# A change to a kernel

A Trainium2 kernel in raw Bass. Each change is traced through the code before it is run; then its result is given, and at the end why.

## The inputs

From the reference program:

~~~python
kernel_name = 'mk_macaron_d2_jaxref_r8_e247c4'
~~~

The reference program's inputs, by name, type and shape:

~~~text
L0_attn_x: float32 [4, 1024, 128]
L0_attn_router_w: float32 [128, 4]
L0_attn_in_w: float32 [4, 128, 772]
L0_attn_conv_w: float32 [4, 512, 4]
L0_attn_conv_b: float32 [4, 512]
L0_attn_dt_bias: float32 [4, 4]
L0_attn_A_log: float32 [4, 4]
L0_attn_D_skip: float32 [4, 4]
L0_attn_norm_w: float32 [4, 256]
L0_attn_out_w: float32 [4, 256, 128]
L0_ffn_w1s: float32 [128, 512]
L0_ffn_w2s: float32 [128, 512]
L0_ffn_w3s: float32 [512, 128]
L0_ffn_W1: float32 [8, 128, 512]
L0_ffn_W2: float32 [8, 128, 512]
L0_ffn_W3: float32 [8, 512, 128]
L0_ffn_Wg: float32 [128, 8]
L1_attn_w_q: float32 [16, 128]
L1_attn_b_q: float32 [16]
L1_attn_w_k: float32 [16, 128]
L1_attn_b_k: float32 [16]
L1_ffn_W1: float32 [8, 128, 512]
L1_ffn_b1: float32 [8, 512]
L1_ffn_W2: float32 [8, 512, 128]
L1_ffn_b2: float32 [8, 128]
L1_ffn_Wg: float32 [128, 8]
L1_ffn_bg: float32 [8]
~~~

## The kernel

This version passes the check below. Parts that the changes do not touch are left out, as marked.

~~~python
import numpy as np
import concourse.bass as bass
from concourse import mybir
from contextlib import ExitStack
F32 = mybir.dt.float32
BF16 = mybir.dt.bfloat16
I32 = mybir.dt.int32
U32 = mybir.dt.uint32
ALU = mybir.AluOpType
ACT = mybir.ActivationFunctionType
AX = mybir.AxisListType
ds = bass.ds
STAGES = ("ffn0", "mamba", "ffn0", "ffn1", "attn", "ffn1")
P = 128
D = 128
BATCH, SEQ = 4, 1024
TOK = BATCH * SEQ
NT = TOK // P
# ... lines 19 to 24 left out
ME, MH = 4, 4
ZW, CW = 256, 512
HD = ZW // MH
MEH = ME * MH
NM = ME + MEH
# ... lines 30 to 32 left out
class Signal:
    def __init__(self, nc, ctx, name, unit=1, lead=LEAD):
        self.sem = ctx.enter_context(nc.semaphore(name))
        self.unit = unit
        self.base = self.lead = lead * unit
    def at(self, n):
        return n * self.unit + self.base
    def close(self, total):
        self.base += total * self.unit
# ... lines 42 to 67 left out
def bcast(ap, axis, n):
    shape = list(ap.shape)
    return ap.unsqueeze(axis).to_broadcast(shape[:axis] + [n] + shape[axis:])
# ... lines 71 to 120 left out
def normalised(k, back, router, nr, loads, keep_rows):
# ... lines 122 to 132 left out
    rows = k.xn_rows.rearrange("(p t) d -> p t d", t=NT)
    ps_t, ps_r = k.ps[:, 0:2, :], k.ps[:, 2:4, :]
    k.start()
    with nc.Block() as block:
# ... lines 137 to 173 left out
        def _(sp):
# ... lines 175 to 177 left out
            if keep_rows:
                for g in range(NG):
                    sp.wait_ge(xn_ready.sem, xn_ready.at(g + 1))
                    sp.dma_start(rows[:, g * GRP:(g + 1) * GRP, :], xn[:, g * GRP:(g + 1) * GRP, :]).then_inc(stored.sem, 16)
# ... lines 182 to 238 left out
def take_back(k, dve, g, top, back, returned):
    if not top:
        return
    V = k.nc.vector
# ... lines 243 to 249 left out
    for c in range(top):
        for j in range(GRP):
            t = g * GRP + j
            xt = k.x[:, t * D:(t + 1) * D]
            ins = V.scalar_tensor_tensor(xt, back[:, g, c, j, :], k.gate[:, c, t:t + 1], xt, ALU.mult, ALU.add)
# ... lines 255 to 266 left out
def route(k, top, slots, alone):
# ... lines 268 to 278 left out
    V = nc.vector
    k.start()
    with nc.Block() as block:
        @block.vector
        def _(dve):
            do = Chain(dve, own)
            logit, eq, sel = L3, r3[4], [r3[0], r3[1]]
            for c in range(top):
                do(V.tensor_reduce(k.best[:, c, :], logit, AX.X, ALU.max))
                do(V.tensor_tensor(eq, logit, bcast(k.best[:, c, :], 2, NE), ALU.is_equal))
                do(V.tensor_tensor(eq, eq, bcast(k.falling[:, :], 1, NT), ALU.mult))
                do(V.tensor_reduce(k.small[:, 0:NT], eq, AX.X, ALU.max))
                do(V.tensor_tensor(sel[c], eq, bcast(k.small[:, 0:NT], 2, NE), ALU.is_equal))
                if c + 1 < top:
                    do(V.scalar_tensor_tensor(r3[3], sel[c], -1e30, L3, ALU.mult, ALU.add))
# ... lines 294 to 317 left out
            do(V.tensor_tensor(e3[3], e3[2], bcast(k.e8[:, 2, :], 2, NT), ALU.add))
# ... lines 319 to 326 left out
            do(V.tensor_scalar(k.erow[:, 0:slots], k.iota[:, 0:slots], k.e8[:, 1, 1:2], None, ALU.is_ge))
            for e in range(2, NE):
                do(V.scalar_tensor_tensor(k.erow[:, 0:slots], k.iota[:, 0:slots], k.e8[:, 1, e:e + 1],
                                          k.erow[:, 0:slots], ALU.is_ge, ALU.add))
# ... lines 331 to 368 left out
    V = k.nc.vector
# ... lines 370 to 379 left out
    V, table, own = k.nc.vector, k.ps[:, 6, 0:2 * slots], k.place_own
    do = Chain(dve, own)
# ... lines 382 to 396 left out
def open_table(k, slots):
    k.nc.tensor.matmul(k.ps[:, 6, 0:2 * slots], k.ones_bf[:, :], k.zeros_bf[:, 0:2 * slots], start=True,
                       stop=False, skip_group_check=True)
def place_tensor(k, pe, n, r, slots):
    pe.wait_ge(k.onehot.sem, k.onehot.at(n + 1))
    for j in range(GRP):
        ins = k.nc.tensor.matmul(k.ps[:, 6, 0:2 * slots], k.oh_lane[:, r, j, :], k.oh_slot[:, r, j, 0:2 * slots],
                                 start=False, stop=False, skip_group_check=True)
# ... lines 405 to 410 left out
    h1, h2, py = k.ps[:, 0:2, :], k.ps[:, 2:4, :], k.ps[:, 4:6, :]
# ... lines 412 to 471 left out
def experts(k, top, slots):
# ... lines 473 to 480 left out
    ps_t, py = k.ps[:, 0:2, 0:P], k.ps[:, 6:8, 0:D]
# ... lines 482 to 496 left out
    with nc.Block() as block:
# ... lines 498 to 556 left out
        def _(act):
# ... lines 558 to 560 left out
            def rows(s, q, n):
# ... lines 562 to 575 left out
            def step(at, expert):
                if at(0) and top == 2:
                    weights(*at(0), expert(0))
                if at(0):
                    rows(*at(0))
# ... lines 581 to 587 left out
        def _(dve):
# ... lines 589 to 597 left out
            def bias(s, q, n, e):
                dve.wait_ge(up_done.sem, up_done.at(s + 1))
                V.tensor_tensor(k.hb[:, q, :].rearrange("p (b t) -> p b t", b=FB),
                                h1[:, q, :].rearrange("p (b t) -> p b t", b=FB),
                                bcast(k.b1[:, ds(e * FB, FB)], 2, P), ALU.add).then_inc(biased.sem, 1)
# ... lines 603 to 647 left out
def attend(k, w):
# ... lines 649 to 654 left out
    scored, masked, maxed, expd, turned, pt_ready, mixed, added = (
        k.counter(f"attn_{n}") for n in ("scored", "masked", "max_ready", "exp_done", "probs_turned",
                                        "probsT_ready", "mixed", "added"))
    own = k.counter("attn_vector_step")
    with ExitStack() as stack:
        S = k.scope(stack)
# ... lines 661 to 665 left out
        keep, fill = S("keep", [P, P]), S("fill", [P, P])
# ... lines 667 to 675 left out
        with nc.Block() as block:
            @block.gpsimd
            def _(pool):
                nc.gpsimd.affine_select(out=keep[:, :], in_=k.ones[:, :], compare_op=ALU.is_ge, fill=0.0, base=0,
                                        pattern=[[-1, P]], channel_multiplier=1).then_inc(w_turned.sem, 1)
                pool.wait_ge(w_turned.sem, w_turned.at(1))
                nc.gpsimd.tensor_scalar(fill[:, :], keep[:, :], -1.0, 10000.0 / SCALE, ALU.add, ALU.mult
# ... lines 683 to 705 left out
        with nc.Block() as block:
# ... lines 707 to 732 left out
                    pe.wait_ge(pt_ready.sem, pt_ready.at(n))
                    for c in range(q + 1):
                        ins = nc.tensor.transpose(ps_t[:, c * P:(c + 1) * P], probs[:, r, c * P:(c + 1) * P], k.ident[:, :])
                    ins.then_inc(turned.sem, 1)
                def mix(b, q):
                    n, r = b * QB + q, q % 2
                    pe.wait_ge(pt_ready.sem, pt_ready.at(n + 1))
                    pe.wait_ge(added.sem, added.at(n - 1))
                    for c in range(q + 1):
                        ins = nc.tensor.matmul(ps_o[:, r, :], pT[:, r, c * P:(c + 1) * P],
                                               v[:, ds(b * QB + c, 1), :].rearrange("p a d -> p (a d)"),
                                               start=(c == 0), stop=(c == q))
                    ins.then_inc(mixed.sem, 1)
                def step(at):
                    for stage, d in ((score, 0), (mix, -2), (turn, -1)):
                        if at(d):
                            stage(*at(d))
                weave(pe, BATCH, QB, 1, 2, step)
            @block.scalar
            def _(act):
                def exponential(b, q):
                    n, r, width = b * QB + q, q % 2, (q + 1) * P
                    act.wait_ge(maxed.sem, maxed.at(n + 1))
                    act.wait_ge(turned.sem, turned.at(n - 1))
                    act.wait_ge(added.sem, added.at(n - 1))
                    nc.scalar.activation(probs[:, r, 0:width], ps_s[r][:, 0:width], ACT.Exp, scale=SCALE,
                                         bias=nmax[:, r:r + 1], accum_out=total[:, r:r + 1]).then_inc(expd.sem, 1)
                def copy(b, q):
                    n, r, width = b * QB + q, q % 2, (q + 1) * P
                    act.wait_ge(turned.sem, turned.at(n + 1))
                    act.wait_ge(mixed.sem, mixed.at(n - 1))
                    nc.scalar.copy(pT[:, r, 0:width], ps_t[:, 0:width]).then_inc(pt_ready.sem, 1)
                def step(at):
                    for stage, d in ((exponential, 0), (copy, -1)):
                        if at(d):
                            stage(*at(d))
                weave(act, BATCH, QB, 1, 2, step)
            @block.vector
            def _(dve):
                V = nc.vector
                def maximum(b, q):
                    n, r = b * QB + q, q % 2
                    last = ps_s[r][:, q * P:(q + 1) * P]
                    dve.wait_ge(scored.sem, scored.at(n + 1))
                    V.tensor_tensor(last, last, keep[:, :], ALU.mult).then_inc(own.sem, 1)
                    dve.wait_ge(own.sem, own.at(n * 3 + 1))
                    V.tensor_tensor(last, last, fill[:, :], ALU.add).then_inc(own.sem, 1)
                    dve.wait_ge(own.sem, own.at(n * 3 + 2))
                    V.tensor_reduce(top[:, r:r + 1], ps_s[r][:, 0:(q + 1) * P], AX.X, ALU.max).then_inc(own.sem, 1)
                    dve.wait_ge(own.sem, own.at(n * 3 + 3))
                    dve.wait_ge(expd.sem, expd.at(n - 1))
                    V.tensor_scalar(nmax[:, r:r + 1], top[:, r:r + 1], -SCALE, None, ALU.mult).then_inc(maxed.sem, 1)
                def add(b, q):
                    n, r = b * QB + q, q % 2
                    dve.wait_ge(mixed.sem, mixed.at(n + 1))
                    V.reciprocal(inv[:, r:r + 1], total[:, r:r + 1]).then_inc(masked.sem, 1)
                    dve.wait_ge(masked.sem, masked.at(n + 1))
                    xt = k.x[:, ds(n * D, D)]
                    V.scalar_tensor_tensor(xt, ps_o[:, r, :], inv[:, r:r + 1], xt, ALU.mult, ALU.add
                                           ).then_inc(added.sem, 1)
                def step(at):
                    for stage, d in ((maximum, 0), (add, -2)):
                        if at(d):
                            stage(*at(d))
                weave(dve, BATCH, QB, 1, 2, step)
        n = BATCH * QB
        for s in (scored, masked, maxed, expd, turned, pt_ready, mixed, added, q_ready):
            s.close(n)
        own.close(3 * n)
        w_turned.close(2)
        w_ready.close(2)
        projected.close(2 * NG)
        qk_ready.close(2 * NG)
def mamba(k, w):
    nc = k.nc
    with ExitStack() as stack:
        S = k.scope(stack)
        m = Weights()
        m.win, m.wout, m.nw = S("win", [P, ME, ZW + CW + MH]), S("wout", [P, ME, 2, D]), S("nw", [P, ME * 2])
        m.cw, m.cb = S("cw", [P, ME * 4, TAPS]), S("cb", [P, ME * 4])
# ... lines 813 to 819 stand in the diff
        m.rows = S("rows", [P, NT * P], BF16)
        in_w = w["L0_attn_in_w"]
        loads = [
            (m.win[:, :, :], in_w.rearrange("e d n -> d e n")),
            (m.wout[:, :].rearrange("p e b d -> p (e b) d"), w["L0_attn_out_w"].rearrange("e (b p) d -> p (e b) d", p=P)),
            (m.nw[:, :], w["L0_attn_norm_w"].rearrange("e (b p) -> p (e b)", p=P)),
            (m.cw[:, :, :], w["L0_attn_conv_w"].rearrange("e (b p) k -> p (e b) k", p=P)),
            (m.cb[:, :], w["L0_attn_conv_b"].rearrange("e (b p) -> p (e b)", p=P)),
            (m.dtb[:, :], w["L0_attn_dt_bias"].rearrange("e h -> (e h)").unsqueeze(0).to_broadcast([P, MEH])),
            (m.aneg[:, :], w["L0_attn_A_log"].rearrange("e h -> (e h)").unsqueeze(0).to_broadcast([P, MEH])),
        ]
        by_side = w["L0_attn_D_skip"].rearrange("e (b s) -> s (e b)", s=2)
        for side in range(2):
            loads.append((m.dsk[side * HD:(side + 1) * HD, :], by_side[side].unsqueeze(0).to_broadcast([HD, ME * 2])))
        prepare(k, k.mw[:, :], NM, loads, False)
        with ExitStack() as inner:
            mamba_scalars(k, m, k.scope(inner))
        with ExitStack() as inner:
            mamba_units(k, m, k.scope(inner))
class Weights:
    pass
def mamba_scalars(k, m, S):
    nc = k.nc
    N = NT * MEH
    v, av, u, dt, z0 = (S(n, [P, N]) for n in ("v", "av", "u", "dt", "z0"))
    q = m.q
    mx, sm, parts = S("mx", [P, NT]), S("sm", [P, NT]), S("parts", [P, NT, P], BF16)
    parts_ready, rows_turned, rows_copied = (k.counter(f"scalars_{n}") for n in ("parts_ready", "rows_turned", "rows_copied"))
    consts, own, to_act, acted, a_ready, summed = (
        k.counter(f"scalars_{n}") for n in ("constants", "vector_step", "to_scalar", "scalar_step", "a_ready", "summed"))
    lg = k.logits[:, 0:NT * NM].rearrange("p (t n) -> p t n", n=NM)
    by_head = lambda t: t[:, :].rearrange("p (t n) -> p t n", n=MEH)
    ps_acs, ps_tot = k.ps[:, 0, :], k.ps[:, 1, :]
    k.start()
    with nc.Block() as block:
        @block.gpsimd
        def _(pool):
            G = nc.gpsimd
            do = Chain(pool, consts)
# ... lines 859 to 867 stand in the diff
                do(G.affine_select(out=m.pickA[:, :, :], in_=m.pickA[:, :, :], compare_op=ALU.not_equal, fill=1.0,
                                   base=-MEH * part, pattern=[[-1, MEH], [0, P]], channel_multiplier=1))
                pq = m.pickQ[:, :, :].rearrange("p e (h l) -> p e h l", h=MH)
                do(G.affine_select(out=pq, in_=pq, compare_op=ALU.not_equal, fill=1.0, base=-MEH * (3 + part),
                                   pattern=[[-MH, ME], [-1, MH], [0, P]], channel_multiplier=1))
        @block.vector
        def _(dve):
            V = nc.vector
            do = Chain(dve, own)
            def on_scalar(step):
                dve.sem_inc(to_act.sem, 1)
                dve.wait_ge(acted.sem, acted.at(step))
            rout = m.rout[:, :].rearrange("p (t e) -> p t e", e=ME)
            do(V.memset(parts[:, :, :], 0.0))
            do(V.tensor_reduce(mx[:, :], lg[:, :, 0:ME], AX.X, ALU.max))
            do(V.tensor_tensor(rout, lg[:, :, 0:ME], bcast(mx[:, :], 2, ME), ALU.subtract))
            do(V.tensor_tensor(by_head(v), lg[:, :, ME:NM], bcast(m.dtb[:, :], 1, NT), ALU.add))
            do(V.scalar_tensor_tensor(av[:, :], v[:, :], -1.0, v[:, :], ALU.mult, ALU.max))
            on_scalar(3)
            do(V.tensor_reduce(sm[:, :], rout, AX.X, ALU.add))
            do(V.reciprocal(sm[:, :], sm[:, :]))
            do(V.tensor_tensor(rout, rout, bcast(sm[:, :], 2, ME), ALU.mult))
            do(V.tensor_scalar(av[:, :], u[:, :], 1.0, None, ALU.add))
            on_scalar(4)
            do(V.tensor_scalar(av[:, :], av[:, :], -1.0, None, ALU.add))
            do(V.tensor_scalar(z0[:, :], av[:, :], 0.0, None, ALU.is_equal))
            do(V.tensor_add(av[:, :], av[:, :], z0[:, :]))
            do(V.reciprocal(av[:, :], av[:, :]))
            do(V.tensor_mul(dt[:, :], dt[:, :], av[:, :]))
            do(V.tensor_add(dt[:, :], dt[:, :], z0[:, :]))
            do(V.tensor_mul(dt[:, :], dt[:, :], u[:, :]))
            do(V.scalar_tensor_tensor(dt[:, :], v[:, :], 0.0, dt[:, :], ALU.max, ALU.add))
            do(V.tensor_scalar(u[:, :], dt[:, :], 1e-19, None, ALU.max))
            V.scalar_tensor_tensor(by_head(v), by_head(dt), -1.0, bcast(m.aneg[:, :], 1, NT), ALU.mult, ALU.mult
                                   ).then_inc(a_ready.sem, 1)
            on_scalar(5)
            dve.wait_ge(summed.sem, summed.at(1))
            acs = dt
            do(V.tensor_copy(acs[:, :], ps_acs))
            do(V.tensor_sub(q[:, :], q[:, :], acs[:, :]))
            do(V.tensor_tensor(av[:, :], q[:, :], ps_tot, ALU.add))
            on_scalar(8)
            for t in (m.ea, m.cd):
                first = t[:, :].rearrange("p (b c n) -> p b c n", b=BATCH, n=MEH)[:, :, 0, :]
                do(V.memset(first, 0.0))
            for src, first in ((acs, 0), (q, 3)):
                for part in range(3):
                    out = parts[:, :, (first + part) * MEH:(first + part + 1) * MEH]
                    do(V.tensor_copy(out, by_head(src)))
                    if part < 2:
                        do(V.tensor_tensor(by_head(src), by_head(src), out, ALU.subtract))
            dve.sem_inc(parts_ready.sem, 1)
            do(V.tensor_scalar(m.cw[:, :, :], m.cw[:, :, :], 0.5, None, ALU.mult))
            do(V.tensor_scalar(m.cb[:, :], m.cb[:, :], 0.5, None, ALU.mult))
            do(V.tensor_scalar(m.rout[:, :], m.rout[:, :], 0.5, None, ALU.mult))
            for e in range(ME):
                for b in range(2):
                    do(V.tensor_scalar(m.wout[:, e, b, :], m.wout[:, e, b, :], m.nw[:, e * 2 + b:e * 2 + b + 1],
                                       None, ALU.mult))
# ... lines 927 to 933 stand in the diff
            act.wait_ge(to_act.sem, to_act.at(1))
            do(nc.scalar.activation(m.rout[:, :], m.rout[:, :], ACT.Exp))
            do(nc.scalar.activation(u[:, :], av[:, :], ACT.Exp, scale=-1.0))
            do(nc.scalar.activation(m.aneg[:, :], m.aneg[:, :], ACT.Exp))
            act.wait_ge(to_act.sem, to_act.at(2))
            do(nc.scalar.activation(dt[:, :], av[:, :], ACT.Ln))
            act.wait_ge(to_act.sem, to_act.at(3))
            do(nc.scalar.activation(q[:, :], u[:, :], ACT.Ln))
            act.wait_ge(to_act.sem, to_act.at(4))
            do(nc.scalar.activation(m.wst[:, :], av[:, :], ACT.Exp))
            do(nc.scalar.activation(m.ea[:, :], dt[:, :], ACT.Exp))
            do(nc.scalar.activation(m.cd[:, :], ps_tot, ACT.Exp))
            with act.Fori(0, NG // 2) as i:
                for r in range(2):
                    g = i * 2 + r
                    act.wait_ge(rows_turned.sem, rows_turned.at(g + 1))
                    nc.scalar.copy(m.rows[:, ds(g * GRP * P, GRP * P)], k.ps[:, 2 + r, :]).then_inc(rows_copied.sem, 1)
            act.wait_ge(rows_copied.sem, rows_copied.at(NG))
        @block.tensor
        def _(pe):
            pe.wait_ge(consts.sem, consts.at(1))
            pe.wait_ge(a_ready.sem, a_ready.at(1))
            nc.tensor.matmul(ps_acs, m.tri[:, :], v[:, :], start=True, stop=True)
            nc.tensor.matmul(ps_tot, k.ones[:, :], v[:, :], start=True, stop=True).then_inc(summed.sem, 1)
            pe.wait_ge(consts.sem, consts.at(2))
            pe.wait_ge(parts_ready.sem, parts_ready.at(1))
            with pe.Fori(0, NG // 2) as i:
                for r in range(2):
                    g = i * 2 + r
                    pe.wait_ge(rows_copied.sem, rows_copied.at(g - 1))
                    k.settle(pe)
                    for j in range(GRP):
                        ins = nc.tensor.matmul(k.ps[:, 2 + r, j * P:(j + 1) * P],
                                               parts[:, ds(g * GRP + j, 1), :].rearrange("p a n -> p (a n)"),
                                               m.identb[:, :], start=True, stop=True)
                    ins.then_inc(rows_turned.sem, 1)
    parts_ready.close(1)
# ... lines 971 to 977 stand in the diff
    summed.close(1)
def mamba_units(k, m, S):
    nc = k.nc
    NJ = SEQ // P
    NP = BATCH * ME
    NU, NB = NP * NJ, CW // P
# ... lines 984 to 998 stand in the diff
    gown, init = k.counter("batch_gain_step"), k.counter("group_init")
    piece = k.ps[:, 0:2, :].rearrange("p b n -> p (b n)")
    bankZ, bankX, bankL, bankY, bankS, bankYT = (k.ps[:, i, :] for i in range(2, 8))
    bankCB, bankO = bankX[:, 3 * P:4 * P], bankYT[:, ZW:ZW + D]
    heads = lambda t: t.rearrange("p (h d) -> p h d", h=MH)
    third = k.xn[:, :, :].rearrange("p (b j) d -> p b (j d)", b=NB)
    def channels(pas, blk):
        return third[:, blk, :] if pas % 3 == 2 else xbc[:, pas % 3, blk, :]
    def inc(ins, sig):
        ins.then_inc(sig.sem, 1)
    def wait(eng, sig, n):
        if n > 0:
            eng.wait_ge(sig.sem, sig.at(n))
    def unit(u):
        pas, j = divmod(u, NJ)
        seq, e = divmod(pas, ME)
        return pas, e, j, seq * NJ + j
    def piece_of(t, lag):
        first = t - lag + PIECE
        n = first // 2
        return n if first % 2 == 0 and 0 <= n < NP * NB else None
    steps = range(-PIECE, NU + CLOSE + 1)
    ok = lambda u: 0 <= u < NU
    k.start()
    with nc.Block() as block:
        @block.tensor
        def _(pe):
            def project(n):
                pas, blk = divmod(n, NB)
                seq, e = divmod(pas, ME)
                wait(pe, a["conv"], n)
                for half in range(2):
                    ins = nc.tensor.matmul(piece[:, half * 512:(half + 1) * 512],
                                           m.win[:, e, ZW + blk * P:ZW + (blk + 1) * P],
                                           k.xnT[:, seq * SEQ + half * 512:seq * SEQ + (half + 1) * 512],
                                           start=True, stop=True)
                inc(ins, a["proj"])
            def z_unit(u):
                _, e, _, tile = unit(u)
                wait(pe, b["z_gate"], u)
                inc(nc.tensor.matmul(bankZ[:, 0:ZW], k.xnT[:, tile * P:(tile + 1) * P], m.win[:, e, 0:ZW],
                                     start=True, stop=True), b["z"])
            def open_unit(u):
                pas, e, j, tile = unit(u)
                cols = slice(j * P, (j + 1) * P)
# ... lines 1044 to 1050 stand in the diff
                    ins = nc.tensor.transpose(bankX[:, blk * P:(blk + 1) * P], channels(pas, blk)[:, cols], k.ident[:, :])
# ... lines 1052 to 1060 stand in the diff
                inc(ins, b["exponent"])
            def mix_unit(u):
                pas, e, j, _ = unit(u)
                r, cols = u % 2, slice(j * P, (j + 1) * P)
                wait(pe, b["XB"], u + 1)
                wait(pe, b["Xw"], u + 1)
                wait(pe, b["state"], u)
                inc(nc.tensor.matmul(bankS[:, 0:ZW], XB[:, r, ZW:ZW + P], Xw[:, r, :], start=True, stop=True), b["s"])
                wait(pe, b["t2"], u)
                nc.tensor.matmul(bankY[:, ZW:2 * ZW], channels(pas, 3)[:, cols], state[:, e, :], start=True, stop=True)
                for h in range(MH):
                    hd = slice(h * HD, (h + 1) * HD)
                    if h % 2 == 0:
                        blk = h // 2
                        nc.tensor.matmul(bankY[:, blk * P:(blk + 1) * P], channels(pas, blk)[:, cols],
                                         m.diagD[:, e * 2 + blk, :], start=True, stop=False, skip_group_check=True)
                    if h == 0:
                        wait(pe, b["M"], u + 1)
                    ins = nc.tensor.matmul(bankY[:, hd], M[:, r, h * P:(h + 1) * P], XB[:, r, hd], start=False, stop=True,
                                           skip_group_check=True)
                inc(ins, b["y"])
            def turn_unit(u):
                wait(pe, b["y2"], u + 1)
                wait(pe, b["added"], u)
                for blk in range(2):
                    ins = nc.tensor.transpose(bankYT[:, blk * P:(blk + 1) * P], y2[:, u % 8, blk * P:(blk + 1) * P],
                                              k.ident[:, :])
                inc(ins, b["yT_turned"])
            def out_unit(u):
                _, e, _, _ = unit(u)
                wait(pe, b["yT"], u + 1)
                for blk in range(2):
                    ins = nc.tensor.matmul(bankO, yT[:, u % 2, blk * P:(blk + 1) * P],
                                           m.wout[:, e, blk, :], start=(blk == 0), stop=(blk == 1))
                inc(ins, b["out"])
            wait(pe, init, 1)
            for t in steps:
                if ok(t + ZLEAD):
                    z_unit(t + ZLEAD)
                if ok(t + OPEN):
                    open_unit(t + OPEN)
                if ok(t - CLOSE):
                    turn_unit(t - CLOSE)
                if ok(t):
                    mix_unit(t)
                if ok(t - CLOSE):
                    out_unit(t - CLOSE)
                if piece_of(t, 0) is not None:
                    project(piece_of(t, 0))
        @block.scalar
        def _(act):
            A = nc.scalar
            def begin(n):
                e, blk = n // NB % ME, n % NB
                c = e * NB + blk
                wait(act, a["proj"], n + 1)
                wait(act, a["silu"], n - 1)
                inc(A.activation(cv[:, n % 2, :], piece[:, :], ACT.Identity, scale=m.cw[:, c, TAPS - 1:TAPS],
                                 bias=m.cb[:, c:c + 1]), a["started"])
            def tanh_piece(n):
                wait(act, a["conv"], n + 1)
                wait(act, a["silu"], n)
                inc(A.activation(th[:, :], cv[:, n % 2, :], ACT.Tanh), a["tanh"])
            def z_unit(u):
                wait(act, b["z"], u + 1)
                wait(act, b["y2"], u - 7)
                inc(A.activation(sz[:, u % 8, :], bankZ[:, 0:ZW], ACT.Tanh, scale=0.5), b["z_tanh"])
            def open_unit(u):
                r = u % 2
                wait(act, b["x_turned"], u + 1)
                wait(act, b["y"], u - 1)
                inc(A.copy(XB[:, r, :], bankX[:, 0:ZW + P]), b["XB"])
                wait(act, b["exponent"], u + 1)
                wait(act, b["M"], u - 1)
                inc(A.activation(L[:, r, :], bankL, ACT.Exp), b["L"])
            def square(u):
                wait(act, b["y2"], u + 1)
                wait(act, b["squared"], u)
                wait(act, gain_ready, u // GRP - 1)
                inc(A.activation(sq[:, :], y2[:, u % 8, :], ACT.Square, scale=0.5 * float(ZW) ** -0.5,
                                 accum_out=ss[:, u // GRP % 2, u % GRP:u % GRP + 1]), b["squared"])
            def close_unit(u):
                wait(act, b["yT_turned"], u + 1)
                wait(act, b["out"], u - 1)
                inc(A.copy(yT[:, u % 2, :], bankYT[:, 0:ZW]), b["yT"])
            A.activation(k.spare[:, 1:2], k.zero[:, 0:1], ACT.Exp)
            for t in steps:
                if piece_of(t, 1) is not None:
                    begin(piece_of(t, 1))
                if ok(t + ZLEAD):
                    z_unit(t + ZLEAD)
                if ok(t + OPEN):
                    open_unit(t + OPEN)
                if ok(t - CLOSE):
                    close_unit(t - CLOSE)
                if piece_of(t, 2) is not None:
                    tanh_piece(piece_of(t, 2))
                if ok(t - 1):
                    square(t - 1)
        @block.vector
        def _(dve):
            V = nc.vector
            def tap(n, i):
                e, blk = n // NB % ME, n % NB
                c = e * NB + blk
                if i == 0:
                    wait(dve, a["started"], n + 1)
                else:
                    wait(dve, tap_done, 2 * n + i)
                back = TAPS - 1 - i
                out = cv[:, n % 2, back:SEQ]
                inc(V.scalar_tensor_tensor(out, piece[:, 0:SEQ - back], m.cw[:, c, i:i + 1], out, ALU.mult, ALU.add),
                    tap_done if i < 2 else a["conv"])
            def twice_sigmoid(n):
                wait(dve, a["tanh"], n + 1)
                inc(V.tensor_scalar(th[:, :], th[:, :], 1.0, None, ALU.add), a["sigmoid"])
            def gate(u):
# ... lines 1178 to 1189 stand in the diff
                wait(dve, b["carried"], u + 1)
                wait(dve, b["y"], u + 1)
                inc(V.tensor_tensor(state[:, e, :], bankS[:, 0:ZW], carried[:, u % 2, :], ALU.add), b["state"])
            def decayed(u):
                _, e, _, tile = unit(u)
                c = tile * MEH + e * MH
                wait(dve, b["t2"], u)
                inc(V.tensor_tensor(heads(t1[:, :]), heads(bankY[:, ZW:2 * ZW]), bcast(m.ea[:, c:c + MH], 2, HD), ALU.mult),
                    t1_done)
            def summed(u):
                wait(dve, t1_done, u + 1)
                wait(dve, b["y2"], u - 1)
                inc(V.tensor_tensor(t2[:, u % 2, :], t1[:, :], bankY[:, 0:ZW], ALU.add), b["t2"])
            def add(u):
                _, _, _, tile = unit(u)
                wait(dve, b["out"], u + 1)
                wait(dve, gain_ready, u // GRP + 1)
                xt = k.x[:, tile * D:(tile + 1) * D]
                inc(V.scalar_tensor_tensor(xt, bankO, gain[:, u // GRP % 2, u % GRP:u % GRP + 1], xt, ALU.mult, ALU.add), b["added"])
            inc(V.memset(state[:, :, :], 0.0), init)
            wait(dve, init, 1)
            for t in steps:
                if piece_of(t, 2) is not None:
                    tap(piece_of(t, 2), 2)
# ... lines 1214 to 1219 stand in the diff
                if ok(t):
                    next_state(t)
                    decayed(t)
                if ok(t):
                    summed(t)
                if ok(t - CLOSE):
                    add(t - CLOSE)
                if piece_of(t, 1) is not None:
                    tap(piece_of(t, 1), 1)
                if piece_of(t, 2) is not None:
                    twice_sigmoid(piece_of(t, 2))
        @block.gpsimd
        def _(pool):
            G = nc.gpsimd
            def silu_piece(n):
                pas, blk = divmod(n, NB)
                wait(pool, a["sigmoid"], n + 1)
                wait(pool, b["y"], (pas - 2) * NJ)
                inc(G.tensor_tensor(channels(pas, blk), th[:, :], cv[:, n % 2, :], ALU.mult), a["silu"])
            def weigh(u):
                _, e, _, tile = unit(u)
                c, r = tile * MEH + e * MH, u % 2
                wait(pool, b["XB"], u + 1)
                wait(pool, b["s"], u - 1)
                inc(G.tensor_tensor(heads(Xw[:, r, :]), heads(XB[:, r, 0:ZW]), bcast(m.wst[:, c:c + MH], 2, HD), ALU.mult),
                    b["Xw"])
            def carry(u):
                _, e, _, tile = unit(u)
                c = tile * MEH + e * MH
                wait(pool, b["state"], u)
                inc(G.tensor_tensor(heads(carried[:, u % 2, :]), heads(state[:, e, :]), bcast(m.cd[:, c:c + MH], 2, HD),
                                    ALU.mult), b["carried"])
            def gated(u):
                wait(pool, b["t2"], u + 1)
                wait(pool, b["z_gate"], u + 1)
                wait(pool, b["yT_turned"], u - 7)
                wait(pool, b["squared"], u - 7)
                inc(G.tensor_tensor(y2[:, u % 8, :], t2[:, u % 2, :], sz[:, u % 8, :], ALU.mult), b["y2"])
            def normalise(n):
                r = n % 2
                _, e, _, tile = unit(n * GRP)
                rout = m.rout[:, :].rearrange("p (t e) -> p t e", e=ME)[:, tile:tile + GRP, e]
                wait(pool, b["squared"], (n + 1) * GRP)
                wait(pool, b["added"], (n - 1) * GRP)
                inc(G.tensor_tensor(rs[:, r, :], ss[:, r, :], k.eps[:, 0:GRP], ALU.add), gown)
                wait(pool, gown, n * 2 + 1)
                inc(G.tensor_tensor(rs[:, r, :], rs[:, r, :], k.minus_half[:, 0:GRP], ALU.pow), gown)
                wait(pool, gown, n * 2 + 2)
                inc(G.tensor_tensor(gain[:, r, :], rs[:, r, :], rout, ALU.mult), gain_ready)
            wait(pool, init, 1)
            for t in steps:
                if ok(t):
                    carry(t)
                if ok(t + OPEN):
                    weigh(t + OPEN)
                if ok(t):
                    gated(t)
                if t % GRP == 1 and 0 <= (t - 5) // GRP < NQ:
                    normalise((t - 5) // GRP)
                if piece_of(t, 3) is not None:
                    silu_piece(piece_of(t, 3))
    for s in a.values():
        s.close(NP * NB)
    for s in b.values():
        s.close(NU)
    tap_done.close(NP * NB * 2)
    t1_done.close(NU)
    gain_ready.close(NQ)
    gown.close(NQ * 2)
    init.close(1)
def setup(k, w):
    nc = k.nc
    k.counter("settled")
    loads, made, own = k.counter("setup_loads", 16), k.counter("setup_made"), k.counter("setup_step")
    S = k.sb
    k.x, k.xnT = S("x", [P, NT * D]), S("xnT", [P, TOK])
    k.xn = S("xn", [P, NT, D])
    k.stat, k.mv, k.rstd = S("stat", [P, 2, GRP, 6]), S("mv", [P, 2, GRP, 2]), S("rstd", [P, 2, GRP])
    k.logits = S("logits", [P, NT * NM])
    k.ident, k.ones, k.zero = S("ident", [P, P]), S("ones", [P, P]), S("zero", [P, 1])
    k.ones_bf, k.zeros_bf, k.before = S("ones_bf", [P, P], BF16), S("zeros_bf", [P, 2 * SLOTS2], BF16), S("before", [P, P], BF16)
# ... lines 1301 to 1315 left out
    k.ps = k.ctx.enter_context(nc.psum_tensor("ps", [P, 8, 512], F32))
    k.xn_rows = nc.dram_tensor("xn_rows", [TOK, D], F32, kind="Internal").ap()
# ... lines 1318 to 1327 left out
    with nc.Block() as block:
# ... lines 1329 to 1334 left out
        def _(pool):
            G = nc.gpsimd
            do = Chain(pool, made)
            do(G.memset(k.ones[:, :], 1.0))
            do(G.affine_select(out=k.ident[:, :], in_=k.ones[:, :], compare_op=ALU.is_equal, fill=0.0, base=0,
                               pattern=[[1, P]], channel_multiplier=-1))
            do(G.affine_select(out=k.before[:, :], in_=k.ones[:, :], compare_op=ALU.is_gt, fill=0.0, base=0,
                               pattern=[[1, P]], channel_multiplier=-1))
            do(G.memset(k.zero[:, :], 0.0))
            do(G.memset(k.minus_half[:, :], -0.5))
            do(G.memset(k.eps[:, :], EPS))
            do(G.iota(k.iota[:, :], pattern=[[1, P]], base=0, channel_multiplier=0, allow_small_or_imprecise_dtypes=True))
            do(G.tensor_copy(k.iota_bf[:, :], k.iota[:, :]))
            for top in (1, 2):
                do(G.iota(k.lane[:, top - 1:top], pattern=[[1, 1]], base=0, channel_multiplier=NT * top,
                          allow_small_or_imprecise_dtypes=True))
                do(G.iota(k.nobody[:, top - 1, :], pattern=[[P, SLOTS2]], base=TOK * top + 1, channel_multiplier=1,
                          allow_small_or_imprecise_dtypes=True))
            do(G.iota(k.tile_of[:, :], pattern=[[1, 2 * NT]], base=1, channel_multiplier=0, allow_small_or_imprecise_dtypes=True))
            do(G.iota(k.falling[:, :], pattern=[[-1, NE]], base=NE, channel_multiplier=0, allow_small_or_imprecise_dtypes=True))
# ... lines 1355 to 1395 left out
        S = k.scope(stack)
# ... lines 1397 to 1412 left out
def ffn1(k, w):
    nc = k.nc
    done = k.counter("router_biased")
    with ExitStack() as stack:
        S = k.scope(stack)
# ... lines 1418 to 1429 left out
        with nc.Block() as block:
            @block.vector
            def _(dve):
                l3 = k.logits[:, 0:NT * NE].rearrange("p (t e) -> p t e", e=NE)
                nc.vector.tensor_tensor(l3, l3, bcast(k.bg[:, :], 1, NT), ALU.add).then_inc(done.sem, 1)
# ... lines 1435 to 1459 left out
~~~

## The check

Each version is built for the chip and then run in the instruction-level simulator with its race detector on. The run must end, and the outputs must be finite and agree with the reference within bounds. A version can fail by a data race, a semaphore race, a deadlock, NaN or inf, wrong values, a read of memory that it has not written, or a refusal by the build. The simulator fills memory that was never written with NaN and refuses most reads of bytes that still belong to an earlier tile. The race detector takes semaphore waits and drains, with what follows from them, as order. Queue order serves between TensorE's matmuls and transposes, except in the row-tile case below; on another engine it does not order a compute instruction's write after an earlier compute instruction's read, whatever the distance. It also counts as data races, when nothing orders them, two engines on one PSUM bank and 32-partition quadrant, reads included; two matmuls from different row tiles of one tiling mode into one bank and quadrant; and two Pool instructions in which different Q7 cores both read or both write the same 16 partitions, the cores being counted from each operand's start partition. A wait on an engine's compute instruction covers its earlier compute instructions. Most reads of SBUF or PSUM bytes last written under another tensor's name are refused, padding included.

## Change 1, to the kernel above

~~~diff
--- before.py
+++ after.py
@@ -813,7 +813,6 @@
         m.dtb, m.aneg = (S(n, [P, MEH]) for n in ("dtb", "aneg"))
         m.dsk, m.diagD = S("dsk", [P, ME * 2]), S("diagD", [P, ME * 2, P])
         m.tri, m.identb = S("tri", [P, P]), S("identb", [P, P], BF16)
-        m.future = S("future", [P, MH, P], BF16)
         m.pickA, m.pickQ = S("pickA", [P, MEH, P], BF16), S("pickQ", [P, ME, MH * P], BF16)
         m.rout = S("rout", [P, NT * ME])
         m.wst, m.ea, m.cd, m.q = (S(n, [P, NT * MEH]) for n in ("wst", "ea", "cd", "q"))
@@ -859,9 +858,6 @@
             do(G.affine_select(out=m.tri[:, :], in_=k.ones[:, :], compare_op=ALU.is_ge, fill=0.0, base=0,
                                pattern=[[1, P]], channel_multiplier=-1))
             do(G.tensor_copy(m.identb[:, :], k.ident[:, :]))
-            do(G.memset(m.future[:, :, :], 0.0))
-            do(G.affine_select(out=m.future[:, :, :], in_=m.future[:, :, :], compare_op=ALU.is_ge, fill=-1e30,
-                               base=0, pattern=[[0, MH], [1, P]], channel_multiplier=-1))
             do(G.memset(m.pickA[:, :, :], 0.0))
             do(G.memset(m.pickQ[:, :, :], 0.0))
             for part in range(3):
@@ -927,7 +923,7 @@
             for n in range(ME * 2):
                 do(V.tensor_scalar(m.diagD[:, n, :], k.ident[:, :], m.dsk[:, n:n + 1], None, ALU.mult))
             k.scalar_steps = do.n
-            dve.wait_ge(consts.sem, consts.at(12))
+            dve.wait_ge(consts.sem, consts.at(10))
         @block.scalar
         def _(act):
             do = Chain(act, acted)
@@ -971,7 +967,7 @@
     rows_turned.close(NG)
     rows_copied.close(NG)
     own.close(k.scalar_steps)
-    consts.close(12)
+    consts.close(10)
     to_act.close(4)
     acted.close(8)
     a_ready.close(1)
@@ -984,15 +980,17 @@
     NQ = NU // GRP
     OPEN, ZLEAD, CLOSE = 1, 4, 6
     PIECE = 13
+    LARGE = 3e38
     cv, th = S("cv", [P, 2, SEQ]), S("th", [P, SEQ])
     xbc, sz = S("xbc", [P, 2, NB, SEQ]), S("sz", [P, 8, ZW])
     state, carried = S("state", [P, ME, ZW]), S("carried", [P, 2, ZW])
     XB, L, M, Xw = S("XB", [P, 2, ZW + P]), S("L", [P, 2, MH * P]), S("M", [P, 2, MH * P]), S("Xw", [P, 2, ZW])
     t1, t2, y2, yT, sq = S("t1", [P, ZW]), S("t2", [P, 2, ZW]), S("y2", [P, 8, ZW]), S("yT", [P, 2, ZW]), S("sq", [P, ZW])
+    past = S("past", [P, P])
     ss, rs, gain = S("ss", [P, 2, GRP]), S("rs", [P, 2, GRP]), S("gain", [P, 2, GRP])
     names = ("proj", "started", "conv", "tanh", "sigmoid", "silu")
     a = {n: k.counter(f"piece_{n}") for n in names}
-    names = ("z", "z_tanh", "z_gate", "x_turned", "cb", "exponent", "XB", "L", "M", "Xw", "y", "s", "carried", "state",
+    names = ("z", "z_tanh", "z_gate", "x_turned", "cb", "exponent", "XB", "masked", "L", "M", "Xw", "y", "s", "carried", "state",
              "t2", "y2", "squared", "yT_turned", "yT", "out", "added")
     b = {n: k.counter(f"unit_{n}") for n in names}
     tap_done, t1_done, gain_ready = k.counter("piece_tap"), k.counter("unit_t1"), k.counter("batch_gain")
@@ -1044,7 +1042,7 @@
                 if j == 0:
                     wait(pe, a["silu"], pas * NB + 4)
                 wait(pe, b["XB"], u)
-                wait(pe, b["M"], u)
+                wait(pe, b["masked"], u)
                 inc(nc.tensor.matmul(bankCB, channels(pas, 2)[:, cols], channels(pas, 3)[:, cols], start=True, stop=True),
                     b["cb"])
                 for blk in range(3):
@@ -1052,9 +1050,7 @@
                 inc(ins, b["x_turned"])
                 wait(pe, b["L"], u)
                 rows = m.rows[:, tile * P:(tile + 1) * P]
-                nc.tensor.matmul(bankL, m.identb[:, :], m.future[:, :, :].rearrange("p h l -> p (h l)"),
-                                 start=True, stop=False, skip_group_check=True)
-                nc.tensor.matmul(bankL, rows, m.pickQ[:, e, :], start=False, stop=False, skip_group_check=True)
+                nc.tensor.matmul(bankL, rows, m.pickQ[:, e, :], start=True, stop=False, skip_group_check=True)
                 for h in range(MH):
                     ins = nc.tensor.matmul(bankL[:, h * P:(h + 1) * P], m.pickA[:, e * MH + h, :], rows,
                                            start=False, stop=(h == MH - 1), skip_group_check=True)
@@ -1178,12 +1174,17 @@
                 wait(dve, b["z_tanh"], u + 1)
                 inc(V.scalar_tensor_tensor(sz[:, u % 8, :], sz[:, u % 8, :], 1.0, bankZ[:, 0:ZW], ALU.add, ALU.mult),
                     b["z_gate"])
+            def mask(u):
+                wait(dve, b["cb"], u + 1)
+                wait(dve, b["M"], u)
+                inc(V.tensor_tensor(past[:, :], bankCB, m.tri[:, :], ALU.mult), b["masked"])
             def matrices(u):
                 r = u % 2
                 wait(dve, b["L"], u + 1)
-                wait(dve, b["cb"], u + 1)
+                wait(dve, b["masked"], u + 1)
                 wait(dve, b["y"], u - 1)
-                inc(V.tensor_tensor(heads(M[:, r, :]), heads(L[:, r, :]), bcast(bankCB, 1, MH), ALU.mult), b["M"])
+                inc(V.scalar_tensor_tensor(heads(M[:, r, :]), heads(L[:, r, :]), LARGE, bcast(past[:, :], 1, MH),
+                                           ALU.min, ALU.mult), b["M"])
             def next_state(u):
                 _, e, _, _ = unit(u)
                 wait(dve, b["s"], u + 1)
@@ -1214,6 +1215,7 @@
                 if ok(t + ZLEAD):
                     gate(t + ZLEAD)
                 if ok(t + OPEN):
+                    mask(t + OPEN)
                     matrices(t + OPEN)
                 if piece_of(t, 1) is not None:
                     tap(piece_of(t, 1), 0)
~~~

### Trace

1. The hunks in the diff's order.
   - `m.future` (bf16 [128, 4, 128], 1,024 B per partition) is gone.
   - Its memset and affine_select on GpSimd are gone.
   - The final `dve.wait_ge(consts.sem, ...)` goes from 12 to 10, and `consts.close` follows.
   - `LARGE = 3e38`, an fp32 tile `past` [128, 128] (512 B) and a counter `masked` in dict `b` are added.
   - In `open_unit`, the PE wait on `b["M"], u` becomes `b["masked"], u`.
   - The identb × future matmul into bankL is dropped, and the `rows` × `pickQ` matmul takes `start=True`.
   - On VectorE, `mask(u)` reads bankCB and writes `past`. `matrices(u)` reads `past` and L with min and multiply.
   - The loop calls `mask(t + OPEN)` ahead of `matrices(t + OPEN)`.

2. Does the constant count hold? Chain `consts` covers tri (1), identb (2), the pickA memset (3), the pickQ memset (4), then 3 parts × 2 selects = 6, so 10. Before, two more gave 12. PE waits `consts.at(1)` before using `m.tri` and `consts.at(2)` before `m.identb`. Those positions precede the removed pair, so both numbers still name the same instructions. This count agrees.

3. Space: 1,024 B leave the outer scope and 512 B enter the units scope, so the peak in `mamba_units` falls. `past` is fully written by `mask(0)` before `matrices(0)` reads it, under the wait `b["masked"], u + 1`. No unwritten read arises there.

4. Is bankL opened correctly without the future matmul? bankL is 512 fp32 columns, one bank. `m.pickQ[:, e, :]` is MH*P = 512 columns wide, so the `start=True` matmul overwrites every column of all 128 partitions and sets their bits. The four 128-column matmuls then accumulate. The Trainium skill's PSUM page says the first matmul's flag clears bits over the whole bank, and here that same matmul covers the bank. `wait(pe, b["L"], u)` precedes it, so the old exponent has been read.

5. Are the mask values equal? `m.tri` keeps 1.0 where l − p ≥ 0 and 0 elsewhere. `future` had −1e30 exactly where l − p < 0, so the orientation is the same. On masked positions the exponent is now positive and Exp may give inf in L. `min(L, 3e38)` makes it finite, and 3e38 × 0 = 0. On kept positions the exponent is a sum of decays ≤ 0 up to rounding, so the min does nothing. M should be finite and correct. Whether an inf stored in L alone is objected to is not shown by the code.

6. Operand rules: `mask` has one PSUM input (bankCB) and one SBUF input (`m.tri`), fp32, with SBUF output, all from partition 0. `matrices` has two SBUF inputs from partition 0 with an immediate scalar. Both are legal on VectorE. `heads(...)` is [P, 4, 128], and `bcast(past, 1, 4)` is [P, 4, 128].

7. Can the new waits form a cycle? `open_unit(0)` waits `masked, 0`, skipped by `if n > 0`. `mask(0)` waits cb 1. `matrices(0)` waits L 1, then masked 1. `open_unit(1)` waits XB 1 and masked 1, and `mask(1)` waits cb 2 and M 1. M 1 came from the preceding `matrices(0)` on the same queue. For the last unit, `mask(NU-1)` waits cb NU, which `open_unit(NU-1)` supplies. `masked` gets NU increments and closes with NU in `for s in b.values()`. No cycle appears.

8. Reuse of `past`: `mask(u)` writes after `wait(dve, b["M"], u)`, meaning `matrices(u-1)` has finished reading. Ordered.

9. Who else touches the bank that `mask` reads? `bankCB` is `bankX[:, 3 * P:4 * P]`, and bankX is `k.ps[:, 3, :]`. In `open_unit(u)` the PE issues the CB matmul with `inc(..., b["cb"])` and then, with no wait between them in the printed lines, three `nc.tensor.transpose(bankX[:, blk * P:(blk + 1) * P], ...)`, and only the last increments `x_turned`. These write columns 0 to 383 of PSUM bank 3 on all 128 partitions.

10. What did the old reader wait for? `matrices(u)` read bankCB after `wait(dve, b["L"], u + 1)`. The Exp for u is issued on ScalarE after `A.copy(XB[:, r, :], bankX[:, 0:ZW + P])` and after `exponent` u+1, which PE increments after the transposes. So L at u+1 covered both the transposes and the ScalarE read of bank 3. The cb wait alone did not.

11. What does the new reader wait for? `mask(0)` waits `b["cb"]` at 1 only, since `M` at 0 is skipped. At cb = 1 the three transposes of unit 0 are still to run, and nothing in `mask(0)` follows `x_turned`, XB, exponent or L. Does an earlier VectorE wait cover them? In step t = −1 the queue holds `tap(..., 2)` where a piece falls due and `gate(3)`, whose wait is `z_tanh` at 4. ScalarE issues `z_unit(3)` before `open_unit(0)` in that step, and PE issues `z_unit(3)` before `open_unit(0)`. Neither orders the transposes before `mask(0)`.

12. In the other direction, do the transposes wait for `mask(u)`? Their preceding waits are XB u and masked u, that is, unit u−1. The wait for masked u+1 comes only in `open_unit(u+1)`. So VectorE's read of bank 3 and PE's writes to bank 3 are unordered, in every unit.

13. ScalarE's copy of unit u waits `x_turned` u+1 and `y` u−1, neither following `mask(u)`. It reads bank 3 too, so a second unordered pair exists. A middle unit, u = 60: `mask(60)` waits cb 61 and M 60, while the copy waits x_turned 61 and y 59. The same gap remains. Columns 384 to 511 against 0 to 383 do not help, because the Trainium skill's PSUM page says two engines on one bank and quadrant collide whatever the address, reads against reads included.

14. Ranking: the accesses in steps 12 and 13 lack an ordering on every schedule, already in unit 0. The possible inf in L is later in dependency and is clamped before use. The forecast is a PSUM bank conflict on bank 3 between `mask` on VectorE and the transposes on TensorE (or the XB copy on ScalarE), reported as a data race.

Verdict before the run: it fails with a data race (chance of passing: 4 in 100).

### Result

The version produced NaN or inf.

~~~text
NonfiniteError: dt.float32@ps_set+2048:[[4096, 128], [1, 512]]_acted has 2267 nonfinite elements, 3.45916748046875%
~~~

## Trying a fix

The message names an activation output. Offset 2048 at 512 columns per bank is bank 4, `bankL`; [128, 512] holds 65,536 elements, of which 2267 are 3.459%. Without the `future` matmul, masked exponents reach `ACT.Exp` unbounded. Exp overflows before `matrices` applies `LARGE`; step 5 left open whether that inf is refused. Its claim of exponents at most 0 is also wrong: `q` holds `Ln(u)` minus `acs`, so a kept exponent includes ln dt and may be positive. The bound must therefore act before Exp, well above ln dt and below 88.7, where fp32 overflows. VectorE can apply it exactly in `bankL`, where a Relu pass bounded at 0 would alter kept values. Steps 9 to 13 show a second fault: `mask` needs order after the transposes and the XB copy.

~~~diff
--- before.py
+++ after.py
@@ -981,5 +981,5 @@
     OPEN, ZLEAD, CLOSE = 1, 4, 6
     PIECE = 13
-    LARGE = 3e38
+    LARGE = 80.0
     cv, th = S("cv", [P, 2, SEQ]), S("th", [P, SEQ])
     xbc, sz = S("xbc", [P, 2, NB, SEQ]), S("sz", [P, 8, ZW])
@@ -1127,5 +1127,5 @@
                 wait(act, b["y"], u - 1)
                 inc(A.copy(XB[:, r, :], bankX[:, 0:ZW + P]), b["XB"])
-                wait(act, b["exponent"], u + 1)
+                wait(act, b["masked"], u + 1)
                 wait(act, b["M"], u - 1)
                 inc(A.activation(L[:, r, :], bankL, ACT.Exp), b["L"])
@@ -1177,4 +1177,7 @@
             def mask(u):
                 wait(dve, b["cb"], u + 1)
+                wait(dve, b["XB"], u + 1)
+                wait(dve, b["exponent"], u + 1)
+                V.tensor_scalar(bankL, bankL, LARGE, None, ALU.min)
                 wait(dve, b["M"], u)
                 inc(V.tensor_tensor(past[:, :], bankCB, m.tri[:, :], ALU.mult), b["masked"])
@@ -1184,6 +1187,5 @@
                 wait(dve, b["masked"], u + 1)
                 wait(dve, b["y"], u - 1)
-                inc(V.scalar_tensor_tensor(heads(M[:, r, :]), heads(L[:, r, :]), LARGE, bcast(past[:, :], 1, MH),
-                                           ALU.min, ALU.mult), b["M"])
+                inc(V.tensor_tensor(heads(M[:, r, :]), heads(L[:, r, :]), bcast(past[:, :], 1, MH), ALU.mult), b["M"])
             def next_state(u):
                 _, e, _, _ = unit(u)
~~~

Exp now sees at most 80, about 5.5e34, and multiplication by a zero in `past` removes it; kept exponents stay untouched. Exp waits for `masked`, which covers the earlier clamp, and PE reopens `bankL` only after `L`. The `XB` wait orders bank 3. The new risk is a cycle, since Exp now depends on VectorE's queue, but `mask(u)` needs only the XB copy and exponent, both ahead of that Exp. No counter or space is added. Chance of passing: 88 in 100.

The patched version passed the check.

The run confirms that bounding `bankL` at 80 before Exp removes the nonfinite result; it was not run on a chip. The patch cures the fault. Exp now waits for an extra VectorE pass, and the mask is now ordered after the transposes and the copy. The added bank 3 order was not tested alone. "`mask(u)` needs only the XB copy and exponent" is false: it also waits for `cb` and `M`.

## Why change 1 failed

The check lists "NaN or inf" as a failure without confining it to the outputs, and the message shows that an activation's result is tested. A bound therefore has to act before `ACT.Exp`. The `identb` × `future` matmul did that, by adding −1e30 where l < p.

The second fault has its own rule, stated in the check: two engines on one PSUM bank and quadrant need an order, reads included. The old reader of `bankCB` had it through `wait(dve, b["L"], u + 1)`, which follows the transposes and the XB copy.

On a chip (not run) the printed arithmetic clamps inf to 3e38 and multiplies it by 0, so for this fault only the checker objects. The failing version's bank 3 conflict is a separate fault that would harm a chip.

The trace in hindsight. Step 5 reached the place. It wrote that Exp "may give inf in L", then left it with "Whether an inf stored in L alone is objected to is not shown by the code", although the check names inf beside its demand that the outputs be finite. Step 14 then ranked it behind as "clamped before use", but that clamp runs on VectorE after ScalarE has already produced the value.

Step 5 also put no size on the exponent: up to 127 steps of decay with the sign reversed, plus ln dt, where about 88.7 is enough. Its bound of 0 on kept positions is false because of that same ln dt, and a clamp at 0 taken from it could have changed correct values. Its statement that on masked positions the exponent "is now positive" is too wide for the same reason: a small dt can make ln dt negative enough to outweigh a short span of reversed decay.

Steps 9 to 13 describe a second fault that the message does not name. The printed waits leave `mask(u)` unordered with the transposes and the XB copy on bank 3. The patched version adds that order through `XB`. That conflict was not what stopped the run.

To carry over. When a mask moves from before an Exp to after it, estimate the largest exponent that Exp then sees and treat an overflow in the Exp result itself as a failure of this check, even if a later min and zero would remove it.
